# A change to a kernel

A Trainium2 kernel in raw Bass. Each change is traced through the code before it is run; then its result is given, and at the end why.

## The inputs

From the reference program:

~~~python
kernel_name = 'mk_early_fusion_d1_tok_img512_r4_7e329e'
~~~

The reference program's inputs, by name, type and shape:

~~~text
x: float32 [8, 1, 128, 128]
txt: float32 [8, 128, 128]
L0_tok_W1_w: float32 [128, 256]
L0_tok_W1_b: float32 [128]
L0_tok_W1_sw: float32 [128, 256]
L0_tok_W1_sb: float32 [128]
L0_tok_W2_w: float32 [128, 256]
L0_tok_W2_b: float32 [128]
L0_tok_W2_sw: float32 [128, 256]
L0_tok_W2_sb: float32 [128]
L0_tok_W3_w: float32 [128, 128]
L0_tok_W3_b: float32 [128]
L0_tok_eps_in1: float32 [256]
L0_tok_eps_out1: float32 [128]
L0_tok_eps_in2: float32 [256]
L0_tok_eps_out2: float32 [128]
L0_attn_Wq: float32 [128, 256]
L0_attn_bq: float32 [256]
L0_attn_Wk: float32 [128, 256]
L0_attn_bk: float32 [256]
L0_attn_Wv: float32 [128, 128]
L0_attn_bv: float32 [128]
L0_ffn_gate_w: float32 [8, 128]
L0_ffn_w1: float32 [8, 512, 128]
L0_ffn_w2: float32 [8, 128, 512]
L0_ffn_w3: float32 [8, 512, 128]
L0_ffn_sw1: float32 [512, 128]
L0_ffn_sw2: float32 [128, 512]
~~~

## The kernel

This version passes the check below. Parts that the changes do not touch are left out, as marked.

~~~python
import math
import numpy as np
import concourse.bass as bass
from concourse import mybir
from contextlib import ExitStack
B, IMG_SIDE, PATCH = 8, 128, 16
SIDE = IMG_SIDE // PATCH
N_IMG, N_TXT = SIDE * SIDE, 128
SEQ = N_IMG + N_TXT
D = 128
T = B * SEQ // 128
PAIRS = B // 2
TJ = 3
PT = TJ * 128
HEADS, DH = 8, 16
HS = 2 * HEADS
HSC = 8
LAM = 0.5
KC = PATCH * PATCH // 128
E, I = 8, 512
IC = I // 128
SLOT_TILES = (B * SEQ + E * 127) // 128
EPS = 1e-5
NPART = 3
Q_PARTS = (0, 1, 2, 0, 1, 0)
K_PARTS = (2, 1, 0, 1, 0, 0)
Q_COPIES = ((48, 0, 32), (80, 0, 16))
K_COPIES = ((48, 16, 32), (80, 32, 16))
SROWS = 16 * len(K_PARTS)
SHALF = SEQ - 128
# ... lines 31 to 33 left out
HB = XW + D
NSEP = 7
# ... lines 36 to 42 stand in the diff
    at, out = 0, {}
    for name, n in cols.items():
        out[name] = slice(at, at + n)
        at += n
    return out, at
def build_kernel(nc, xT, txt, wn, npack, rows, wpack, cpack, w13, w2, out):
    F32, BF16 = mybir.dt.float32, mybir.dt.bfloat16
    I32, U32 = mybir.dt.int32, mybir.dt.uint32
    ALU, ACT, AX = mybir.AluOpType, mybir.ActivationFunctionType, mybir.AxisListType
# ... lines 52 to 57 left out
    with ctx:
        def sb(name, shape, dt=F32):
            return ctx.enter_context(nc.sbuf_tensor(name, shape, dt))
        def sem(name):
            return ctx.enter_context(nc.semaphore(name))
        s_banks = ctx.enter_context(nc.psum_tensor("s_banks", [128, 4, 512], F32))
        bank = [s_banks[:, i, :] for i in range(4)] + [ctx.enter_context(nc.psum_tensor(f"bank{i}", [128, 512], F32)) for i in range(4, 8)]
        NST = 3
        SF = HS * PT // 2
# ... lines 67 to 80 left out
        def W(name):
            return wp_sb[:, WC[name]]
# ... lines 83 to 86 left out
        ident = C("ident")
# ... lines 88 to 90 left out
        wq_s = sb("wq_s", [128, 2 * D])
        hv = sb("hv", [128, T])
        wt = free_k[:, 2048:2304].rearrange("p (c n) -> p c n", c=KC)
        w1n = free_k[:, 2304:2560].rearrange("p (c n) -> p c n", c=KC)
# ... lines 95 to 102 stand in the diff
        gm = free_q[:, 1024:1536]
        ex = free_q[:, 1536:2048]
# ... lines 105 to 109 left out
        stats = sb("stats", [128, T, 6])
        mv = sb("mv", [128, T, 2])
        ve = sb("ve", [128, T])
        rstd = sb("rstd", [128, T])
        ln_u = sb("ln_u", [128, T])
        ln_b = sb("ln_b", [128, T])
        NF = 4
        NW = 3
        f_ring = sb("f_ring", [128, NF, PT])
        r1, r1v = sb("r1", [128, PT]), sb("r1v", [128, PT])
        parts = sb("parts", [128, NF, NPART, PT], BF16)
# ... lines 121 to 123 left out
        q_st, k_st = [[stacks[:, (2 * i + m) * 2 * SF:(2 * i + m + 1) * 2 * SF].rearrange("p (g t) -> p g t", g=HS) for i in range(NST)] for m in range(2)]
        vaug = sb("vaug", [128, T, HEADS, 32])
        smax = sb("smax", [128, 2, TJ, HS])
        mx_r = sb("mx_r", [128, TJ, HSC])
        mx_s = sb("mx_s", [128, 2, TJ, NPART, HSC], BF16)
# ... lines 129 to 135 stand in the diff
        o2 = sb("o2", [128, TJ * D])
        lg = sb("lg", [128, T, E])
# ... lines 138 to 181 left out
        assert spaces["stack"][1] <= 2 * SF and spaces["exp"][1] <= 2 * GH * 2 * SEQ
# ... lines 183 to 189 stand in the diff
        dve_step, pool_step = sem("dve_step"), sem("pool_step")
        diag_done, eo_mm = sem("diag_done"), sem("eo_mm")
        noisy = sem("noisy")
        tok_mm = sem("tok_mm")
        inner_done, mr_done, rec_done = sem("inner_done"), sem("mr_done"), sem("rec_done")
        ex_done = sem("ex_done")
        act_done = sem("act_done")
        h_mm = sem("h_mm")
        hn_ready, hn_act = sem("hn_ready"), sem("hn_act")
# ... lines 199 to 201 left out
        bq_done = sem("bq_done")
        misc_ready = sem("misc_ready")
        out_read = sem("out_read")
        f_done = sem("f_done")
        hi_done, mid_done = sem("hi_done"), sem("mid_done")
        split_done = [sem(f"split_done{i}") for i in range(NF)]
        part_ld = [[sem(f"part_ld{i}{c}") for c in range(2)] for i in range(NST)]
        stack_ld = [[sem(f"stack_ld{i}{c}") for c in range(2)] for i in range(NST)]
        max_ld = [[sem(f"max_ld{i}{c}") for c in range(2)] for i in range(NST)]
        init_done = sem("init_done")
        late_max = [sem(f"late_max{i}") for i in range(3)]
# ... lines 213 to 219 stand in the diff
        st_ready, exp_done = sem("st_ready"), sem("exp_done")
# ... lines 221 to 234 left out
        CASTS = 3
# ... lines 236 to 244 stand in the diff
            outs = [("out", p - 1, j) for j in range(TJ)] if p >= 1 else []
# ... lines 246 to 251 left out
        misc_no = {item: n for n, item in enumerate(misc_order)}
        SH_BANKS = (0, 2, 3, 4, 5)
        last_bank = 6 + misc_no[("hnT", 0, 3)] % 2
        SY_BANKS = (13 - last_bank, last_bank, 0)
        UP_BANKS, XT_BANK, Y_BANKS, RANK_BANK = ((2, 3), (4, 5)), 1, (6, 7), 1
# ... lines 257 to 272 stand in the diff
        ORDER = (0, 2, 1)
        def batches(j):
            return {0: [(0, 128, 0)], 1: [(0, SHALF, 0), (SHALF, 128 - SHALF, 1)], 2: [(0, 128, 1)]}[j]
        def copies(n):
# ... lines 277 to 292 stand in the diff
            h_txt = h[:, :, :].rearrange("p (a j) d -> p a j d", j=TJ)
            txt_v = txt.rearrange("(a j) n d -> n a j d", j=2)
            sp.dma_start(np_sb[:, :], npack).then_inc(ld_np, 16)
            sp.dma_start(c_sb[:, 0:256], cpack[:, 0:256]).then_inc(ld_id, 16)
            sp.dma_start(wn_sb, wn).then_inc(ld_wn, 16)
# ... lines 298 to 300 left out
            sp.dma_start(c_sb[:, 256:CN], cpack[:, 256:CN]).then_inc(ld_c, 16)
            sp.dma_start(wp_sb[:, :], wpack).then_inc(ld_wp, 16)
            sp.dma_start(rows_sb[:, :, :], rows.to_broadcast([128, 2, 128])).then_inc(ld_rows, 16)
            for j in range(2):
                sp.dma_start(h_txt[:, 1:PAIRS, 2 * j, :], txt_v[:, 1:PAIRS, j, :]).then_inc(ld_txt[1], 16)
# ... lines 306 to 326 stand in the diff
                for st, copies in ((q_st[b], Q_COPIES), (k_st[b], K_COPIES)):
                    for to, at, n in copies:
                        sp.dma_start(st[to:to + n, HSC * ch:HSC * (ch + 1), :], st[at:at + n, HSC * ch:HSC * (ch + 1), :]).then_inc(stack_ld[b][ch], 16)
# ... lines 330 to 351 stand in the diff
                gather_parts(p, 1)
                copy_blocks(p, 1)
                if p == 2:
                    sp.wait_ge(zero_done, 1)
                    sp.dma_start(hx_dram[0:1, :], empty[0:1, 0:XW]).then_inc(rows_st, 16)
# ... lines 357 to 375 left out
            for tc in range(3):
                sp.wait_ge(sh_add, tc + 1)
                sp.dma_start(hb_v[:, 4 * tc:4 * tc + 4, XW:HB], h[:, 4 * tc:4 * tc + 4, :]).then_inc(base_st, 16)
        @block.gpsimd
        def _(pool):
            steps = [0]
            def link(ins):
# ... lines 383 to 405 stand in the diff
                link(pool.tensor_tensor(r1[:, :], f, pr[:, 0, :], ALU.subtract))
                pool.tensor_scalar(pr[:, 1, :], r1[:, :], 1.0, 0.0, ALU.mult, ALU.add).then_inc(mid_done, 1)
                pool.wait_ge(mid_done, r - ACT_SPLITS + 1)
                pool.tensor_tensor(pr[:, 2, :], r1[:, :], pr[:, 1, :], ALU.subtract).then_inc(split_done[r % NF], 1)
                pool.wait_ge(split_done[r % NF], r // NF + 1)
# ... lines 411 to 419 left out
            link(pool.tensor_scalar(hnj[:, :, 0, D], hnj[:, :, 0, D], 1.0, float(N_IMG), ALU.mult, ALU.add))
            link(pool.tensor_scalar(hnj[0:N_IMG, :, 1, D], hnj[0:N_IMG, :, 1, D], 1.0, -float(N_TXT), ALU.mult, ALU.add))
# ... lines 422 to 449 stand in the diff
            def load_late_max(p, ch):
                pool.wait_ge(mx_evac, 2 * p + ch + 1)
                if p >= NST:
                    pool.wait_ge(st_ready, TJ * HEADS * (p - NST + 1))
# ... lines 454 to 489 left out
                pool.wait_ge(stored[i], 16 * len(range(i, SLOT_TILES, NY)))
# ... lines 491 to 505 stand in the diff
                act.wait_ge(lnb_done, k)
                for t in ts:
                    act.activation(hn[:, t, 0:D], h[:, t, :], ACT.Identity, bias=ln_b[:, t:t + 1], scale=rstd[:, t:t + 1]).then_inc(hn_act, 1)
            def copy_hnT(n):
                if n >= PAIRS:
                    act.wait_ge(misc_ready, misc_no[("hnT", 0, n - PAIRS)] + 1)
                else:
                    act.wait_ge(tr_done, copies(n))
                c = PT * (n % PAIRS)
                src = mbank(("hnT", 0, n - PAIRS)) if n >= PAIRS else bank[(5, 4)[n % 2]]
                act.activation(hnT[:, c:c + PT], src[:, 0:PT], ACT.Copy).then_inc(hnT_done, 1)
# ... lines 517 to 520 left out
            def copy_hnT0_img():
                act.wait_ge(tr_done, 2)
# ... lines 523 to 563 stand in the diff
                act.wait_ge(av_done, 3 * (half + 1))
                if half >= 2 and half % 2 == 0 and bb == 0:
# ... lines 566 to 610 stand in the diff
                for hd in range(HEADS):
# ... lines 612 to 660 left out
        def _(dve):
# ... lines 662 to 666 left out
            def step(ins):
                steps[0] += 1
                ins.then_inc(dve_step, 1)
                return steps[0]
            def rsqrt_steps(y, v, u):
                yield dve.tensor_scalar(y.bitcast(I32), v.bitcast(I32), -0.5, float(0x5F3759DF), ALU.mult, ALU.add)
                for _ in range(3):
                    yield dve.tensor_tensor(u, v, y, ALU.mult)
                    yield dve.scalar_tensor_tensor(u, u, -0.5, y, ALU.mult, ALU.mult)
                    yield dve.scalar_tensor_tensor(y, u, 1.5, y, ALU.add, ALU.mult)
# ... lines 677 to 699 left out
            def ln_bias(sl):
                dve.scalar_tensor_tensor(ln_b[:, sl], mv[:, sl, 0], -1.0, rstd[:, sl], ALU.mult, ALU.mult).then_inc(lnb_done, 1)
# ... lines 702 to 705 left out
            def norm_steps(sl):
                n = step(dve.tensor_scalar(ve[:, sl], mv[:, sl, 1], EPS, None, ALU.add))
                yield
                dve.wait_ge(dve_step, n)
                for ins in rsqrt_steps(rstd[:, sl], ve[:, sl], ln_u[:, sl]):
                    n = step(ins)
                    yield
                    dve.wait_ge(dve_step, n)
            for m, (bb, ss) in enumerate((("b1", "sb1"), ("b2", "sb2"))):
# ... lines 715 to 720 stand in the diff
                for kc in range(KC):
                    n = step(dve.scalar_tensor_tensor(wt[:, kc, :], bank[6][:, 128 * m:128 * (m + 1)], noise[:, 2 * m + kc:2 * m + kc + 1],
# ... lines 723 to 751 left out
            def image_tokens(i):
                a0, n = ((0, 1), (1, 1), (2, PAIRS - 2))[i]
                dve.wait_ge(h_mm, i + 1)
                pb = peb[:, :].rearrange("p (a d) -> p a d", a=1).to_broadcast([128, n, D])
                src = bank[5] if i == 2 else bank[4]
                at = D * (2 * i if i < 2 else 1)
                return step(dve.tensor_tensor(hj[:, a0:a0 + n, 1, :], src[:, at:at + n * D].rearrange("p (a d) -> p a d", a=n), pb, ALU.add))
            def take_v(p):
                item = ("proj", p, 4)
                dve.wait_ge(misc_ready, misc_no[item] + 1)
# ... lines 762 to 772 stand in the diff
                dve.wait_ge(s_ready, g + 1)
                if p >= 2 and g % (TJ * HEADS) == 0:
# ... lines 775 to 777 left out
            def split_steps(p, ch):
# ... lines 779 to 783 left out
                src = smax[:, p % 2, :, HSC * ch:HSC * (ch + 1)]
# ... lines 785 to 818 left out
                def wide(ap):
                    return ap.rearrange("p (t a) -> p t a", a=1).to_broadcast([128, n, E])
# ... lines 821 to 841 left out
            def ln_scale(t0, t1):
                ln_rstd(slice(t0, t1))
# ... lines 844 to 850 stand in the diff
            n = step(dve.tensor_tensor(peb[:, :], C("pe"), rows_sb[:, 0, :], ALU.add))
            next(norm_txt, None)
            dve.wait_ge(dve_step, n)
            def image_norm():
# ... lines 855 to 859 left out
                dve.wait_ge(dve_step, n)
                n = step(dve.bn_aggr(mv[:, 1, :], stats[:, 1, :]))
# ... lines 862 to 878 stand in the diff
            text = text_steps()
# ... lines 880 to 902 stand in the diff
                n = step(dve.scalar_tensor_tensor(inner[:, c], tok_bank(2, 0), bn_[:, 0:1], inner[:, c], ALU.add, ALU.mult))
                yield
                dve.wait_ge(dve_step, n)
# ... lines 906 to 949 stand in the diff
                        for i in range(TJ):
# ... lines 951 to 955 left out
                        if hd % 4 == 3:
                            splitting = split_steps(p + 1, hd // 4)
# ... lines 958 to 1057 left out
        def _(pe):
# ... lines 1059 to 1065 left out
            def gates(i, m):
                c = GROUPS[i]
                pe.wait_ge(ld_xr if i else ld_x, 16)
                pe.wait_ge(noisy, m + 2)
                for kc in range(KC):
                    ins = pe.matmul(tok_bank(i, m), (w1n, w2n)[m][:, kc, :], x_sb[:, kc, c], start=(kc == 0), stop=(kc == KC - 1))
                ins.then_inc(tok_mm, 1)
            def image_tokens(i):
                pe.wait_ge(act_done, i + 1)
                pe.wait_ge(ld_wp, 16)
                for a in ((0,), (1,), range(2, PAIRS))[i]:
                    dst = bank[5][:, D * (a - 1):D * a] if i == 2 else bank[4][:, 2 * D * a:2 * D * a + D]
                    ins = pe.matmul(dst, g_sb[:, 128 * a:128 * (a + 1)], W("w3"), start=True, stop=True)
                ins.then_inc(h_mm, 1)
            def transposes(n):
                if n == 1:
# ... lines 1082 to 1088 stand in the diff
                    pe.wait_ge(hnT_done, copies(n - 2))
                if n >= PAIRS:
                    wait_bank(("hnT", 0, n - PAIRS))
                dst = mbank(("hnT", 0, n - PAIRS)) if n >= PAIRS else bank[(5, 4)[n % 2]]
# ... lines 1093 to 1100 left out
            def transposes0_img():
                pe.wait_ge(hn_ready, 3)
# ... lines 1103 to 1121 stand in the diff
                n = misc_no[item]
                if n >= 2:
                    pe.wait_ge(*evacuated(misc_order[n - 2]))
            def proj(p, n):
                tok = slice(PT * p, PT * (p + 1))
                pe.wait_ge(hnT_done, copies(p))
                item = ("proj", p, n)
                wait_bank(item)
                if n < 4:
                    pe.matmul(mbank(item)[:, 0:PT], weight_of(n), hnT[:, tok], start=True, stop=True).then_inc(misc_ready, 1)
                    return
# ... lines 1133 to 1152 stand in the diff
            def score(p, hd, i):
                g = TJ * (HEADS * p + hd) + i
# ... lines 1155 to 1164 left out
            def max_rows(p, ch):
                item = ("max", p, ch)
                pe.wait_ge(cast_done, CASTS)
                pe.wait_ge(mx_split, 2 * p + ch + 1)
                wait_bank(item)
                for j in range(TJ):
                    ins = pe.matmul(mbank(item)[0:NPART * HSC, 128 * j:128 * (j + 1)], mx_s[:, ch, j, :, :].rearrange("p s g -> p (s g)"), ident_b[:, :],
                                    start=True, stop=True)
                ins.then_inc(misc_ready, 1)
            def score_t(p, hd, i):
                g = TJ * (HEADS * p + hd) + i
# ... lines 1176 to 1182 stand in the diff
                    pe.wait_ge(s_max, TJ * HEADS)
# ... lines 1184 to 1272 left out
            gates(0, 0)
            gates(0, 1)
# ... lines 1275 to 1320 stand in the diff
                for hd in range(HEADS):
# ... lines 1322 to 1452 left out
    npack = np.concatenate([n[k] for k in N_COLS], axis=1)
    rows = np.stack([g("tok_W3_b"), g("attn_bv")])[None]
# ... lines 1455 to 1481 left out
~~~

## The check

Each version is built for the chip and then run in the instruction-level simulator with its race detector on. The run must end, and the outputs must be finite and agree with the reference within bounds. A version can fail by a data race, a semaphore race, a deadlock, NaN or inf, wrong values, a read of memory that it has not written, or a refusal by the build. The simulator fills memory that was never written with NaN and refuses most reads of bytes that still belong to an earlier tile.

## Change 1, to the kernel above

~~~diff
--- before.py
+++ after.py
@@ -36,7 +36,7 @@
 T_EARLY = 6
 NO_TOKEN = 4096.0
 GROUPS = (slice(0, 2 * N_IMG), slice(2 * N_IMG, 4 * N_IMG), slice(4 * N_IMG, B * N_IMG))
-LN_FIRST, LN_TEXT, LN_LAST = (3, 4, 5), (6, 8, 9, 11), (7, 10)
+LN_FIRST, LN_REST = (3, 4, 5), (6, 7, 8, 9, 10, 11)
 MISH_TOP = (math.exp(20.0) + 2.0) * math.exp(20.0)
 N_COLS = dict(ei1=KC, ei2=KC, eo1=1, eo2=1, b1=1, sb1=1, b2=1, sb2=1, bq=2, bk=2)
 def columns(cols):
@@ -95,8 +95,8 @@
         w2n = free_k[:, 2560:2816].rearrange("p (c n) -> p c n", c=KC)
         bn_ = sb("bn_", [128, 2])
         bq4 = sb("bq4", [128, 2])
-        bqw4 = sb("bqw4", [128, 2, 2])
-        bw = sb("bw", [128, 2, 4])
+        bw, bqw4, bkw = [sb(n, [128, w]) for n, w in (("bw", 4), ("bqw4", 2), ("bkw", 4))]
+        rows_of = sb("rows_of", [128, 2])
         peb = sb("peb", [128, 128])
         g_sb = free_q[:, 0:512]
         inner = free_q[:, 512:1024]
@@ -129,7 +129,14 @@
         mx_p = sb("mx_p", [NPART * HSC, 2, PT], BF16)
         GH = TJ * HEADS // 2
         p_ring = sb("p_ring", [128, 2, GH, 2, SEQ])
-        qk_wide = p_ring[:, 0, :, :, :].rearrange("p g s q -> p (g s q)")[:, 0:2 * (HS // 4) * PT].rearrange("p (m u t) -> p m u t", m=2, u=HS // 4)
+        EARLY_Q = 2 * PT
+        EARLY_K = EARLY_Q + HS // 4 * PT
+        early = p_ring[:, 0, :, :, :].rearrange("p g s q -> p (g s q)")
+        q_rows = early[:, 0:EARLY_Q].rearrange("p (c t) -> p c t", c=2)
+        k_rows = early[:, EARLY_Q:EARLY_K].rearrange("p (u t) -> p u t", u=HS // 4)
+        wq_rows, wk_rows = [early[:, EARLY_K + 256 * m:EARLY_K + 256 * (m + 1)].rearrange("p (c n) -> p c n", c=2) for m in range(2)]
+        early_parts = p_ring[:, 1, :, :, :].rearrange("p g s q -> p (g s q)")[:, 0:4 * NPART * PT // 2].bitcast(BF16)\
+            .rearrange("p (n s t) -> p n s t", n=4, s=NPART)
         oT = sb("oT", [128, 2, 2, PT])
         rs = sb("rs", [128, TJ, HS])
         o1 = sb("o1", [128, TJ, HS, DH])
@@ -183,7 +190,7 @@
         ld_x, ld_xr, ld_wn, ld_rows, ld_wp, ld_c, ld_id, ld_np = [sem(f"ld_{n}") for n in ("x", "xr", "wn", "rows", "wp", "c", "id", "np")]
         ld_txt = [sem("ld_txt0"), sem("ld_txt1")]
         cast_done = sem("cast_done")
-        bw_zero, ld_bw = sem("bw_zero"), sem("ld_bw")
+        ld_bw, rows_done, w_rows_done = sem("ld_bw"), sem("rows_done"), sem("w_rows_done")
         wq_done = sem("wq_done")
         wide_done, rest_done, hi_act, mid_act = [sem(n) for n in ("wide_done", "rest_done", "hi_act", "mid_act")]
         w_ld, w_cp = sem("w_ld"), sem("w_cp")
@@ -213,7 +220,7 @@
         def max_loaded(p, ch):
             i = 2 * (p - 2) + ch - 1
             return (late_max[i], 16) if i >= 0 else (max_ld[p % NST][ch], 16)
-        ones_done = sem("ones_done")
+        ones_done, ones_late = sem("ones_done"), sem("ones_late")
         v_done = sem("v_done")
         s_ready, s_max = sem("s_ready"), sem("s_max")
         mx_evac, mx_split = sem("mx_evac"), sem("mx_split")
@@ -236,9 +243,8 @@
         STACK_DMAS = len(Q_COPIES) + len(K_COPIES)
         def proj_items(p):
             return [("proj", p, n) for n in range(5)]
-        WIDE = [("wide", u, m) for u in range(HS // 4) for m in range(2)]
-        ROWS0 = [("proj", 0, n) for n in range(5)]
-        misc_order = WIDE[0:2] + ROWS0[0:1] + WIDE[2:4] + ROWS0[1:4] + WIDE[4:6] + ROWS0[4:5] + proj_items(1)[0:2] + WIDE[6:8] + [("max", 0, 0)] + proj_items(1)[2:5]
+        ROWS0 = [("rows", c, m) for c in range(2) for m in range(2)]
+        misc_order = ROWS0[0:2] + proj_items(0)[0:2] + ROWS0[2:4] + proj_items(1)[0:2] + proj_items(0)[2:5] + proj_items(1)[2:4] + [("max", 0, 0), ("proj", 1, 4)]
         for p in range(PAIRS):
             ahead = proj_items(p + 2) if p + 2 < PAIRS else []
             misc_order += ahead[0:2] + [("max", p, 1)] + ahead[2:5]
@@ -257,16 +263,26 @@
         LAST_UP = [UP_BANKS[1][(SLOT_TILES - 1 + i) % 2] for i in range(2)]
         TURN_HEADS = (3, 4, 7)
         OUT_HEADS = (3, 3, 4)
+        TURNS0 = (0, 1, 4, 5, 2, 3, 6, 7)
+        ACT_SPLITS = len(TURNS0)
+        def turn(r):
+            return TURNS0.index(r) if r < ACT_SPLITS else r
+        def parts_of(r):
+            k = turn(r)
+            return early_parts[:, k - NF, :, :] if NF <= k < ACT_SPLITS else parts[:, k % NF, :, :]
+        def slot_sent(r):
+            was = TURNS0[r - ACT_SPLITS] if r < ACT_SPLITS + NF else r - NF
+            return part_ld[was // 4 % NST][was % 4 // 2], 16 * 2 * NPART * (was // 4 // NST + 1)
         def av_head(half):
             return 2 if half == 2 * PAIRS - 2 else 4 * (half % 2) + 3
         def mbank(item):
             return bank[6 + misc_no[item] % 2]
         def evacuated(item):
             kind, p, n = item
-            if kind == "wide":
-                return wide_done, 2 * p + n + 1
+            if kind == "rows":
+                return wide_done, 3 * p + (3 if n else 1)
             if kind == "proj":
-                return (f_done, 4 * p + n + 1) if n < 4 else (v_done, p + 1)
+                return (f_done, turn(4 * p + n) + 1) if n < 4 else (v_done, p + 1)
             if kind == "hnT":
                 return hnT_done, copies(PAIRS + n)
             return (mx_evac, 2 * p + n + 1) if kind == "max" else (out_read, TJ * p + n + 1)
@@ -277,16 +293,14 @@
             return n + 2
         def tok_bank(i, m):
             if i == 2:
-                return bank[5][:, 256 * m:256 * (m + 1)]
+                return bank[(5, 0)[m]][:, 0:256]
             return bank[2 * i + m][:, 0:128]
-        ACT_SPLITS = 8
         def hi_of(r):
-            return (hi_act, r + 1) if r < ACT_SPLITS else (hi_done, r - ACT_SPLITS + 1)
+            return (hi_act, turn(r) + 1) if r < ACT_SPLITS else (hi_done, r - ACT_SPLITS + 1)
         def mid_of(r):
-            return (mid_act, r + 1) if r < ACT_SPLITS else (mid_done, r - ACT_SPLITS + 1)
-        def pair0_tile(g):
-            u, i = divmod(g, 2 * TJ)
-            return u, 2 * u + i % 2, i // 2
+            return (mid_act, turn(r) + 1) if r < ACT_SPLITS else (mid_done, r - ACT_SPLITS + 1)
+        def low_of(r):
+            return split_done[turn(r) % NF], turn(r) // NF + 1
         block = ctx.enter_context(nc.Block())
         @block.sync
         def _(sp):
@@ -306,21 +320,19 @@
             def ones_rows(b):
                 v = k_st[b][SROWS:SROWS + NPART, :, :].rearrange("p g t -> p (g t)").rearrange("p (a c) -> p a c", c=128)
                 o = ones_b[SROWS:SROWS + NPART, :].rearrange("p (a c) -> p a c", a=1).to_broadcast([NPART, HS * PT // 128, 128])
-                sp.dma_start(v, o).then_inc(ones_done, 16)
+                sp.dma_start(v, o).then_inc(ones_done if b < 2 else ones_late, 16)
             def gather_parts(p, ch):
                 b = p % NST
                 if p >= NST:
                     sp.wait_ge(st_ready, TJ * HEADS * (p - NST + 1))
-                for m, st, order in ((0, q_st[b], Q_PARTS), (1, k_st[b], K_PARTS)):
+                todo = [(part, m) for m in range(2) for part in range(NPART)]
+                for part, m in sorted(todo) if p < 2 else todo:
+                    st, order = ((q_st[b], Q_PARTS), (k_st[b], K_PARTS))[m]
                     r = 4 * p + 2 * ch + m
-                    for part in range(NPART):
-                        j = order.index(part)
-                        if part < 2:
-                            sp.wait_ge(*(hi_of, mid_of)[part](r))
-                        else:
-                            sp.wait_ge(split_done[r % NF], r // NF + 1)
-                        sp.dma_start(st[16 * j:16 * (j + 1), HSC * ch:HSC * (ch + 1), :].rearrange("p g t -> p (g t)"),
-                                     parts[:, r % NF, part, :]).then_inc(part_ld[b][ch], 16)
+                    j = order.index(part)
+                    sp.wait_ge(*(hi_of, mid_of, low_of)[part](r))
+                    sp.dma_start(st[16 * j:16 * (j + 1), HSC * ch:HSC * (ch + 1), :].rearrange("p g t -> p (g t)"),
+                                 parts_of(r)[:, part, :]).then_inc(part_ld[b][ch], 16)
             def copy_blocks(p, ch):
                 b = p % NST
                 sp.wait_ge(part_ld[b][ch], 16 * 2 * NPART * (p // NST + 1))
@@ -330,22 +342,27 @@
             sp.wait_ge(cast_done, CASTS)
             ones_rows(0)
             ones_rows(1)
-            for ch in range(2):
-                gather_parts(0, ch)
-                copy_blocks(0, ch)
-            sp.wait_ge(h_mm, 3)
-            ones_rows(2)
             def load_max(p, ch):
                 sp.wait_ge(mx_evac, 2 * p + ch + 1)
                 if p >= NST:
                     sp.wait_ge(st_ready, TJ * HEADS * (p - NST + 1))
                 sp.dma_start(q_st[p % NST][SROWS:SROWS + NPART, HSC * ch:HSC * (ch + 1), :].rearrange("p g t -> p (g t)"), mx_p[:, ch, :])\
                     .then_inc(max_ld[p % NST][ch], 16)
-            for ch in range(2):
-                gather_parts(1, ch)
-                copy_blocks(1, ch)
+            gather_parts(0, 0)
+            gather_parts(1, 0)
+            copy_blocks(0, 0)
+            copy_blocks(1, 0)
+            gather_parts(0, 1)
+            load_max(0, 0)
+            gather_parts(1, 1)
+            copy_blocks(0, 1)
+            load_max(0, 1)
+            copy_blocks(1, 1)
+            sp.wait_ge(h_mm, 3)
+            ones_rows(2)
             for p in range(2, PAIRS):
-                load_max(p - 2, 1)
+                if p > 2:
+                    load_max(p - 2, 1)
                 gather_parts(p, 0)
                 copy_blocks(p, 0)
                 load_max(p - 1, 0)
@@ -383,23 +400,24 @@
                 steps[0] += 1
                 ins.then_inc(pool_step, 1)
                 pool.wait_ge(pool_step, steps[0])
-            pool.memset(bw[:, :, :], 0.0).then_inc(bw_zero, 1)
             pool.memset(vaug[:, :, :, DH + 1:32], 0.0).then_inc(init_done, 1)
             pool.memset(vaug[:, :, :, DH:DH + 1], 1.0).then_inc(init_done, 1)
             pool.memset(one8[:, :], 1.0).then_inc(init_done, 1)
             link(pool.memset(empty[:, :], 0.0))
             pool.memset(empty[:, D:XW], NO_TOKEN).then_inc(zero_done, 1)
             pool.wait_ge(zero_done, 1)
-            def rest(r):
-                pool.wait_ge(hi_act, r + 1)
-                pool.tensor_tensor(f_ring[:, r % NF, :], f_ring[:, r % NF, :], parts[:, r % NF, 0, :], ALU.subtract).then_inc(rest_done, 1)
-            def low(r):
-                pool.wait_ge(rest_done, r + 1)
-                pool.wait_ge(mid_act, r + 1)
-                pool.tensor_tensor(parts[:, r % NF, 2, :], f_ring[:, r % NF, :], parts[:, r % NF, 1, :], ALU.subtract).then_inc(split_done[r % NF], 1)
+            def rest(k):
+                f = f_ring[:, k % NF, :]
+                pool.wait_ge(hi_act, k + 1)
+                pool.tensor_tensor(f, f, parts_of(TURNS0[k])[:, 0, :], ALU.subtract).then_inc(rest_done, 1)
+            def low(k):
+                pr = parts_of(TURNS0[k])
+                pool.wait_ge(rest_done, k + 1)
+                pool.wait_ge(mid_act, k + 1)
+                pool.tensor_tensor(pr[:, 2, :], f_ring[:, k % NF, :], pr[:, 1, :], ALU.subtract).then_inc(split_done[k % NF], 1)
             def split(r):
                 pool.wait_ge(f_done, r + 1)
-                pool.wait_ge(part_ld[(r // 4 - 1) % NST][r % 4 // 2], 16 * 2 * NPART * ((r // 4 - 1) // NST + 1))
+                pool.wait_ge(*slot_sent(r))
                 f, pr = f_ring[:, r % NF, :], parts[:, r % NF, :, :]
                 pool.tensor_scalar(pr[:, 0, :], f, 1.0, 0.0, ALU.mult, ALU.add).then_inc(hi_done, 1)
                 pool.wait_ge(hi_done, r - ACT_SPLITS + 1)
@@ -422,28 +440,32 @@
             link(pool.tensor_scalar(vals[:, :, 1], C("token"), C("token")[:, 0:1], None, ALU.subtract))
             link(pool.tensor_tensor(vals[:, :, 0], C("token"), vals[:, :, 1], ALU.subtract))
             pool.tensor_scalar(vals[:, :, 0], vals[:, :, 0], 1.0, 1.0, ALU.mult, ALU.add).then_inc(ids_done, 1)
+            pool.wait_ge(ld_wp, 16)
+            for c in range(2):
+                for w, name, by in ((wq_rows, "wq", DH ** -0.5), (wk_rows, "wk", 1.0)):
+                    src = W(name)[:, 128 * c:128 * (c + 1)].rearrange("p (d l a) -> p a l d", l=2, a=4)
+                    dst = w[:, c, :].rearrange("p (a l d) -> p a l d", a=4, l=2)
+                    for l in range(2):
+                        pool.tensor_scalar(dst[:, :, l, :], src[:, :, l, :], by, 0.0, ALU.mult, ALU.add).then_inc(w_rows_done, 1)
             last = GROUPS[2]
-            for r in range(2):
-                rest(r)
-            low(0)
             pool.wait_ge(ex_done, 3)
             link(pool.tensor_scalar(gm[:, last], ex[:, last], 1.0, 2.0, ALU.mult, ALU.add))
             link(pool.tensor_tensor(mu[:, last], gm[:, last], ex[:, last], ALU.mult))
             link(pool.tensor_scalar(mu[:, last], mu[:, last], MISH_TOP, 0.0, ALU.min, ALU.add))
             pool.tensor_scalar(mr[:, last], mu[:, last], 1.0, 2.0, ALU.mult, ALU.add).then_inc(mr_done, 1)
-            for r in range(2, 4):
-                rest(r)
-                low(r - 1)
-            low(3)
+            for k in range(2):
+                rest(k)
+            for k in range(2):
+                low(k)
             pool.wait_ge(rec_done, 1)
             link(pool.tensor_tensor(mu[:, last], mu[:, last], ex[:, last], ALU.mult))
             pool.tensor_tensor(g_sb[:, last], mu[:, last], inner[:, last], ALU.mult).then_inc(act_done, 1)
             pool.wait_ge(act_done, 3)
-            rest(4)
-            for r in range(5, ACT_SPLITS):
-                rest(r)
-                low(r - 1)
-            low(ACT_SPLITS - 1)
+            for k in range(2, ACT_SPLITS, 2):
+                rest(k)
+                rest(k + 1)
+                low(k)
+                low(k + 1)
             pool.wait_ge(split_done[(ACT_SPLITS - 1) % NF], 2)
             for r in range(ACT_SPLITS, 4 * PAIRS):
                 split(r)
@@ -491,15 +513,16 @@
         @block.scalar
         def _(act):
             act.dma_start(x_sb[:, :, GROUPS[0]], xT[:, :, GROUPS[0]]).then_inc(ld_x, 16)
-            act.wait_ge(bw_zero, 1)
             at = NC_["bq"].start
-            biases = npack.rearrange("(d l a) n -> a d l n", l=2, a=4)
+            biases = npack.rearrange("(d l a) n -> a l d n", l=2, a=4)
             for a in range(4):
-                act.dma_start(bw[32 * a:32 * a + DH, :, :], biases[a][:, :, at:at + 4]).then_inc(ld_bw, 16)
-            def exp_gate(i):
+                act.dma_start(bw[32 * a:32 * (a + 1), :], biases[a][:, :, at:at + 4]).then_inc(ld_bw, 16)
+            def exp_half(i):
                 c = GROUPS[i]
-                act.wait_ge(tok_mm, 2 * i + 1 + (i == 2))
+                act.wait_ge(tok_mm, 2 * i + 1)
                 act.activation(ex[:, c], tok_bank(i, 0), ACT.Exp, bias=bn_[:, 0:1]).then_inc(ex_done, 1)
+            def inner_half(i):
+                c = GROUPS[i]
                 act.wait_ge(tok_mm, 2 * i + 2)
                 act.activation(inner[:, c], tok_bank(i, 1), ACT.Identity, bias=bn_[:, 1:2]).then_inc(inner_done, 1)
             def normalise(ts, k):
@@ -523,41 +546,41 @@
                 act.activation(hnT[:, 128:256], bank[4][:, 128:256], ACT.Copy).then_inc(hnT_done, 1)
             def bias_of(n):
                 return N("bk")[:, n // 2:n // 2 + 1] if n % 2 else bq4[:, n // 2:n // 2 + 1]
-            def evac_wide(u, m):
-                act.wait_ge(misc_ready, misc_no[("wide", u, m)] + 1)
-                bias = bw[:, u % 2, 2 + u // 2:3 + u // 2] if m else bqw4[:, u % 2, u // 2:u // 2 + 1]
-                act.activation(qk_wide[:, m, u, :], mbank(("wide", u, m))[:, 0:PT], ACT.Identity, bias=bias).then_inc(wide_done, 1)
-            def hi(r):
-                act.wait_ge(f_done, r + 1)
-                if r >= NF:
-                    act.wait_ge(part_ld[0][r % 4 // 2], 16 * 2 * NPART)
-                act.activation(parts[:, r % NF, 0, :], f_ring[:, r % NF, :], ACT.Copy).then_inc(hi_act, 1)
-            def mid(r):
-                act.wait_ge(rest_done, r + 1)
-                act.activation(parts[:, r % NF, 1, :], f_ring[:, r % NF, :], ACT.Copy).then_inc(mid_act, 1)
+            def evac_rows(c, m, l=0):
+                item = ("rows", c, m)
+                act.wait_ge(misc_ready, misc_no[item] + 1)
+                src = mbank(item)[:, 0:PT]
+                if m == 0:
+                    act.activation(q_rows[:, c, :], src, ACT.Identity, bias=bqw4[:, c:c + 1]).then_inc(wide_done, 1)
+                else:
+                    act.activation(k_rows[:, 2 * c + l, :], src, ACT.Identity, bias=bkw[:, 2 * c + l:2 * c + l + 1], scale=rows_of[:, l:l + 1]).then_inc(wide_done, 1)
+            def hi(k):
+                act.wait_ge(f_done, k + 1)
+                act.activation(parts_of(TURNS0[k])[:, 0, :], f_ring[:, k % NF, :], ACT.Copy).then_inc(hi_act, 1)
+            def mid(k):
+                act.wait_ge(rest_done, k + 1)
+                act.activation(parts_of(TURNS0[k])[:, 1, :], f_ring[:, k % NF, :], ACT.Copy).then_inc(mid_act, 1)
             def evac_proj(p, n):
-                r = 4 * p + n
+                k = turn(4 * p + n)
                 item = ("proj", p, n)
                 act.wait_ge(misc_ready, misc_no[item] + 1)
-                act.wait_ge(split_done[r % NF], r // NF)
-                act.activation(f_ring[:, r % NF, :], mbank(item)[:, 0:PT], ACT.Identity, bias=bias_of(n)).then_inc(f_done, 1)
+                act.wait_ge(split_done[k % NF], k // NF)
+                act.activation(f_ring[:, k % NF, :], mbank(item)[:, 0:PT], ACT.Identity, bias=bias_of(n)).then_inc(f_done, 1)
             def evac_max(p, ch):
                 item = ("max", p, ch)
                 act.wait_ge(misc_ready, misc_no[item] + 1)
                 if p >= 1:
                     act.wait_ge(*max_loaded(p - 1, ch))
                 act.activation(mx_p[:, ch, :], mbank(item)[0:NPART * HSC, 0:PT], ACT.Copy).then_inc(mx_evac, 1)
-                if p + ch >= 1:
-                    return
-                act.wait_ge(mx_evac, 2 * p + ch + 1)
-                act.dma_start(q_st[p % NST][SROWS:SROWS + NPART, HSC * ch:HSC * (ch + 1), :].rearrange("p g t -> p (g t)"), mx_p[:, ch, :])\
-                    .then_inc(max_ld[p % NST][ch], 16)
             def exp(p, hd, i):
                 g = TJ * (HEADS * p + hd) + i
                 act.wait_ge(st_ready, g + 1)
                 half = g // GH
                 if half >= 2:
                     act.wait_ge(av_done, 3 * (half - 1))
+                elif g == GH:
+                    for q in range(2):
+                        act.wait_ge(part_ld[q][1], 16 * 2 * NPART)
                 act.activation(p_ring[:, half % 2, TJ * (hd % 4) + ORDER[i], :, :], bank[2 + g % 2][:, 0:2 * SEQ].rearrange("p (s q) -> p s q", s=2),
                                ACT.Exp).then_inc(exp_done, 1)
             def evac_av(half, bb):
@@ -566,45 +589,46 @@
                     act.wait_ge(misc_ready, misc_no[("out", half // 2 - 1, TJ - 1)] + 1)
                 act.activation(oT[:, half % 2, :, SEQ * bb:SEQ * (bb + 1)],
                                bank[4 + bb][:, 0:2 * SEQ].rearrange("p (s q) -> p s q", s=2), ACT.Copy).then_inc(av_free[bb], 1)
-            exp_gate(0)
+            exp_half(0)
+            inner_half(0)
             act.wait_ge(ld_wp, 16)
             act.activation(wq_s[:, :], W("wq"), ACT.Copy, scale=DH ** -0.5).then_inc(wq_done, 1)
-            exp_gate(1)
+            exp_half(1)
+            inner_half(1)
+            exp_half(2)
             copy_hnT0_txt()
+            inner_half(2)
             copy_hnT0_img()
-            act.wait_ge(bq_done, 2)
-            def f_hi(r):
-                evac_proj(r // 4, r % 4)
-                hi(r)
-            evac_wide(0, 0)
-            evac_wide(0, 1)
+            act.wait_ge(bq_done, 3)
+            act.wait_ge(rows_done, 1)
+            def f_hi(k):
+                evac_proj(TURNS0[k] // 4, TURNS0[k] % 4)
+                hi(k)
+            evac_rows(0, 0)
+            evac_rows(0, 1, 0)
+            evac_rows(0, 1, 1)
             f_hi(0)
-            evac_wide(1, 0)
-            evac_wide(1, 1)
             f_hi(1)
             mid(0)
-            exp_gate(2)
+            evac_rows(1, 0)
+            mid(1)
+            evac_rows(1, 1, 0)
+            evac_rows(1, 1, 1)
+            copy_hnT(1)
             f_hi(2)
-            mid(1)
             f_hi(3)
             mid(2)
-            evac_wide(2, 0)
             mid(3)
-            evac_wide(2, 1)
-            copy_hnT(1)
             f_hi(4)
             f_hi(5)
             mid(4)
-            evac_wide(3, 0)
             mid(5)
-            evac_wide(3, 1)
-            evac_max(0, 0)
             f_hi(6)
             f_hi(7)
             mid(6)
             mid(7)
-            normalise(LN_TEXT, 1)
-            normalise(LN_LAST, 2)
+            evac_max(0, 0)
+            normalise(LN_REST, 1)
             copy_hnT(2)
             copy_hnT(3)
             for p in range(PAIRS):
@@ -715,6 +739,7 @@
                 ins = dve.scalar_tensor_tensor(bn_[:, m:m + 1], N(ss), noise[:, 4 + m:5 + m], N(bb), ALU.mult, ALU.add)
             ins.then_inc(noisy, 1)
             dve.tensor_scalar(bq4[:, :], N("bq"), DH ** -0.5, None, ALU.mult).then_inc(bq_done, 1)
+            dve.tensor_reduce(rows_of[:, :], ident.rearrange("p (a l d) -> p l a d", a=4, l=2), AX.XY, ALU.add).then_inc(rows_done, 1)
             dve.wait_ge(ld_wn, 16)
             dve.wait_ge(eo_mm, 1)
             def noisy_weights(m, wdst, beside=iter(())):
@@ -762,11 +787,10 @@
                 bv = rows_sb[:, 1:2, :].rearrange("p a (h d) -> p a h d", d=DH).to_broadcast([128, TJ, HEADS, DH])
                 dve.tensor_tensor(vaug[:, TJ * p:TJ * (p + 1), :, 0:DH], mbank(item)[:, 0:PT].rearrange("p (j h d) -> p j h d", j=TJ, d=DH),
                                   bv, ALU.add).then_inc(v_done, 1)
-            def row_max0(g):
-                u, hd, i = pair0_tile(g)
-                dve.wait_ge(s_ready, g + 1)
-                a = 2 * (g % 2)
-                dve.tensor_reduce(smax[:, 0, ORDER[i], 2 * hd:2 * hd + 2], s_banks[:, a:a + 2, 0:SEQ], AX.X, ALU.max, negate=True).then_inc(s_max, 1)
+            def row_max0(k):
+                u, i = divmod(k, TJ)
+                dve.wait_ge(s_ready, 2 * (k + 1))
+                dve.tensor_reduce(smax[:, 0, ORDER[i], 4 * u:4 * u + 4], s_banks[:, :, 0:SEQ], AX.X, ALU.max, negate=True).then_inc(s_max, 2)
             def row_max(p, hd, i):
                 g = TJ * (HEADS * p + hd) + i
                 j = ORDER[i]
@@ -844,7 +868,10 @@
                 ln_apply(range(t0, t1))
             mish(0, norm_txt)
             dve.wait_ge(ld_bw, 16 * 4)
-            dve.tensor_scalar(bqw4[:, :, :], bw[:, :, 0:2], DH ** -0.5, None, ALU.mult).then_inc(bq_done, 1)
+            dve.wait_ge(rows_done, 1)
+            dve.tensor_scalar(bqw4[:, :], bw[:, 0:2], DH ** -0.5, None, ALU.mult).then_inc(bq_done, 1)
+            dve.tensor_tensor(bkw[:, :].rearrange("p (c l) -> p c l", c=2), bw[:, 2:4].rearrange("p (c l) -> p c l", l=1).to_broadcast([128, 2, 2]),
+                              rows_of[:, :].rearrange("p (c l) -> p c l", c=1).to_broadcast([128, 2, 2]), ALU.mult).then_inc(bq_done, 1)
             next(norm_txt, None)
             dve.wait_ge(ld_rows, 16)
             dve.wait_ge(ld_c, 16)
@@ -862,17 +889,16 @@
                 yield
                 dve.wait_ge(dve_step, n)
                 yield from norm_steps(slice(1, 2))
-            TEXT = (3, 5) + LN_TEXT
             def text_steps():
                 yield from norm_txt
                 for t in (0, 2):
                     yield ln_apply((t,))
-                dve.wait_ge(ld_txt[1], 32)
-                for t in TEXT:
+            def stats_steps(ts):
+                for t in ts:
                     n = step(dve.bn_stats(stats[:, t, :], h[:, t, :]))
                     yield
                 dve.wait_ge(dve_step, n)
-                for t in TEXT:
+                for t in ts:
                     n = step(dve.bn_aggr(mv[:, t, :], stats[:, t, :]))
                     yield
                 dve.wait_ge(dve_step, n)
@@ -880,23 +906,20 @@
             for _ in image_norm():
                 next(text, None)
             ln_apply((1,))
-            mish(1, text)
             for _ in text:
+                pass
+            mish(1)
+            dve.wait_ge(ld_txt[1], 32)
+            for _ in stats_steps((3, 5)):
                 pass
             def pair1_norm():
                 n = image_tokens(1)
                 yield
                 dve.wait_ge(dve_step, n)
-                n = step(dve.bn_stats(stats[:, 4, :], h[:, 4, :]))
-                yield
-                dve.wait_ge(dve_step, n)
-                n = step(dve.bn_aggr(mv[:, 4, :], stats[:, 4, :]))
-                yield
-                dve.wait_ge(dve_step, n)
-                yield from norm_steps(slice(TJ, T))
+                yield from stats_steps((4,))
+                yield from norm_steps(slice(TJ, 2 * TJ))
                 for t in LN_FIRST:
                     yield ln_apply((t,))
-                yield ln_bias(slice(TJ, T))
             def last_factor():
                 c = GROUPS[2]
                 dve.wait_ge(inner_done, 3)
@@ -906,44 +929,37 @@
                 dve.wait_ge(mr_done, 1)
                 yield dve.reciprocal(ex[:, c], mr[:, c]).then_inc(rec_done, 1)
             def last_norm_steps():
-                sl = slice(7, 11, 3)
                 n = image_tokens(2)
                 yield
                 dve.wait_ge(dve_step, n)
-                for t in LN_LAST:
-                    n = step(dve.bn_stats(stats[:, t, :], h[:, t, :]))
-                yield
-                dve.wait_ge(dve_step, n)
-                for t in LN_LAST:
-                    n = step(dve.bn_aggr(mv[:, t, :], stats[:, t, :]))
-                yield
-                dve.wait_ge(dve_step, n)
-                n = step(dve.tensor_scalar(ve[:, sl], mv[:, sl, 1], EPS, None, ALU.add))
-                yield
-                dve.wait_ge(dve_step, n)
-                for ins in rsqrt_steps(rstd[:, sl], ve[:, sl], ln_u[:, sl]):
-                    n = step(ins)
-                    yield
-                    dve.wait_ge(dve_step, n)
-                yield ln_bias(sl)
-            splitting, pair1, last_mish, last_norm = iter(()), pair1_norm(), last_factor(), last_norm_steps()
-            for a in range(TJ * HEADS):
-                row_max0(a)
-                for _ in range(3):
-                    next(pair1, None)
-                if a in (4, 7):
-                    next(last_mish)
-                if a == 9:
+                yield from stats_steps((7, 10))
+                yield from norm_steps(slice(2 * TJ, T))
+                yield ln_bias(slice(2 * TJ, T))
+            for _ in pair1_norm():
+                pass
+            splitting, last_mish, rest_text, last_norm = iter(()), last_factor(), stats_steps((6, 8, 9, 11)), last_norm_steps()
+            for k in range(TJ * HEADS // 2):
+                row_max0(k)
+                if k == 0:
+                    for _ in last_mish:
+                        pass
+                for _ in range(4 if 1 <= k <= 2 else 0):
+                    next(rest_text, None)
+                if k == 3:
+                    for _ in rest_text:
+                        pass
+                if k == 6:
                     take_v(0)
-                if a == TJ * HEADS - 2:
-                    take_v(1)
-                next(splitting, None)
-                for _ in range((a >= GH + 2) + (a >= GH + 3)):
+                for _ in range(2):
+                    next(splitting, None)
+                for _ in range((0, 0, 0, 0, 5, 4, 0, 2, 3, 4, 4, 0)[k]):
                     next(last_norm, None)
-                if (a + 1) % GH == 0:
-                    splitting = split_steps(0, a // GH)
+                if k == GH // 2 - 1:
+                    splitting = split_steps(0, 0)
             for _ in last_norm:
                 pass
+            take_v(1)
+            splitting = split_steps(0, 1)
             for p in range(PAIRS):
                 for hd in range(HEADS):
                     if p + 1 < PAIRS:
@@ -1082,7 +1098,7 @@
                     pe.wait_ge(hn_ready, 2 * TJ)
                     pe.wait_ge(hnT_done, 2)
                 elif n < PAIRS:
-                    pe.wait_ge(hn_act, len(LN_TEXT) + n - 1)
+                    pe.wait_ge(hn_act, TJ * (n - 1))
                 else:
                     pe.wait_ge(hn_ready, TJ * (n - PAIRS + 3))
                 if n == 3:
@@ -1103,19 +1119,16 @@
                 pe.transpose(bank[4][:, 128:256], hn[:, 1, 0:D], ident).then_inc(tr_done, 1)
             def weight_of(n):
                 return (W("wk") if n % 2 else wq_s)[:, 128 * (n // 2):128 * (n // 2) + 128]
-            def wide(u, m, tiles=range(TJ)):
-                item = ("wide", u, m)
+            def rows(c, m, tiles=range(TJ)):
+                item = ("rows", c, m)
                 if tiles[0] == 0:
                     wait_bank(item)
                 pe.wait_ge(hnT_done, 2 if 1 in tiles else 1)
-                pe.wait_ge(wq_done, 1)
-                w = (W("wk") if m else wq_s[:, :]).rearrange("p (c d g) -> p c d g", c=2, d=DH)
+                pe.wait_ge(w_rows_done, 8)
                 dst = mbank(item)[:, 0:PT].rearrange("p (j t) -> p j t", j=TJ)
                 src = hnT[:, 0:PT].rearrange("p (j t) -> p j t", j=TJ)
                 t = slice(tiles[0], tiles[-1] + 1, tiles[-1] - tiles[0] if len(tiles) == 2 else 1)
-                for a in range(4):
-                    slot = 4 * u + a
-                    ins = pe.matmul(dst[32 * a:32 * a + DH, t, :], w[:, slot // HSC, :, slot % HSC], src[:, t, :], start=True, stop=True)
+                ins = pe.matmul(dst[:, t, :], (wk_rows if m else wq_rows)[:, c, :], src[:, t, :], start=True, stop=True)
                 if 1 in tiles:
                     ins.then_inc(misc_ready, 1)
             def wait_bank(item):
@@ -1133,20 +1146,20 @@
                 for j in range(TJ):
                     ins = pe.matmul(mbank(item)[:, 128 * j:128 * (j + 1)], hnT[:, PT * p + 128 * j:PT * p + 128 * (j + 1)], W("wv"), start=True, stop=True)
                 ins.then_inc(misc_ready, 1)
-            def score0(g):
-                u, hd, i = pair0_tile(g)
+            def score0(k):
+                u, i = divmod(k, TJ)
                 j = ORDER[i]
-                if g < 2:
-                    pe.wait_ge(act_done, g + 1)
+                if k == 0:
+                    pe.wait_ge(act_done, 2)
+                    pe.wait_ge(inner_done, 3)
                 else:
-                    pe.wait_ge(s_max, g - 1)
-                pe.wait_ge(wide_done, 2 * u + 2)
-                for s in range(2):
-                    a = 32 * (2 * (g % 2) + s)
-                    for r0, rn, bb in batches(j):
-                        ins = pe.matmul(bank[2 * (g % 2) + s][r0:r0 + rn, 0:SEQ], qk_wide[a:a + DH, 0, u, 128 * j + r0:128 * j + r0 + rn],
-                                        qk_wide[a:a + DH, 1, u, SEQ * bb:SEQ * (bb + 1)], start=True, stop=True, tile_position=(a, r0))
-                ins.then_inc(s_ready, 1)
+                    pe.wait_ge(s_max, 2 * k)
+                pe.wait_ge(wide_done, 3 * (u // 2) + u % 2 + 2)
+                for r0, rn, bb in batches(j):
+                    for a in range(4):
+                        ins = pe.matmul(bank[a][r0:r0 + rn, 0:SEQ], q_rows[32 * a:32 * (a + 1), u // 2, 128 * j + r0:128 * j + r0 + rn],
+                                        k_rows[32 * a:32 * (a + 1), u, SEQ * bb:SEQ * (bb + 1)], start=True, stop=True, tile_position=(32 * a, r0))
+                ins.then_inc(s_ready, 2)
             def stacked(p, ch):
                 pe.wait_ge(part_ld[p % NST][ch], 16 * 2 * NPART * (p // NST + 1))
                 pe.wait_ge(stack_ld[p % NST][ch], 16 * STACK_DMAS * (p // NST + 1))
@@ -1176,7 +1189,9 @@
                 j = ORDER[i]
                 if g % GH == 0:
                     pe.wait_ge(*max_loaded(p, hd // 4))
-                    pe.wait_ge(ones_done, 16 * NST)
+                    pe.wait_ge(ones_done, 16 * 2)
+                    if p >= 2:
+                        pe.wait_ge(ones_late, 16)
                 if p == 0 and g % GH == 0:
                     stacked(0, hd // 4)
                 if g == 0:
@@ -1275,46 +1290,39 @@
             gates(1, 0)
             gates(1, 1)
             image_tokens(0)
+            gates(2, 0)
             transposes0_txt()
-            wide(0, 0, (0, 2))
+            gates(2, 1)
             transposes0_img()
-            wide(0, 1, (0, 2))
-            wide(0, 0, (1,))
-            wide(0, 1, (1,))
+            rows(0, 0, (0, 2))
+            rows(0, 1, (0, 2))
+            rows(0, 0, (1,))
+            rows(0, 1, (1,))
             image_tokens(1)
             proj(0, 0)
-            for k in range(TJ * HEADS // 2):
-                score0(2 * k)
-                score0(2 * k + 1)
-                if k == 0:
-                    wide(1, 0)
-                    wide(1, 1)
-                elif k == 1:
-                    proj(0, 1)
-                    gates(2, 0)
+            score0(0)
+            proj(0, 1)
+            rows(1, 0)
+            rows(1, 1)
+            transposes(1)
+            proj(1, 0)
+            for k in range(1, TJ * HEADS // 2):
+                score0(k)
+                if k == 1:
+                    proj(1, 1)
                 elif k == 2:
-                    gates(2, 1)
                     proj(0, 2)
                 elif k == 3:
+                    image_tokens(2)
                     proj(0, 3)
-                    wide(2, 0)
                 elif k == 4:
-                    wide(2, 1)
                     proj(0, 4)
-                elif k == 5:
-                    transposes(1)
-                    proj(1, 0)
-                elif k == 6:
-                    proj(1, 1)
-                    wide(3, 0)
+                elif k in (5, 6):
+                    proj(1, k - 3)
                 elif k == 7:
-                    wide(3, 1)
-                    image_tokens(2)
+                    max_rows(0, 0)
                 elif k == 8:
-                    max_rows(0, 0)
-                    proj(1, 2)
-                elif k < 11:
-                    proj(1, k - 6)
+                    proj(1, 4)
             transposes(2)
             transposes(3)
             for p in range(PAIRS):
~~~

### Trace

1. Hunks in order.
- LN_TEXT and LN_LAST merge into LN_REST.
- bw becomes [128,4]; bkw and rows_of are new.
- qk_wide is replaced by q_rows, k_rows, wq_rows and wk_rows in p_ring half 0, and early_parts is added in half 1.
- rows_done, w_rows_done and ones_late are new; bw_zero is gone.
- misc_order (banks 6/7), TURNS0, parts_of, slot_sent and evacuated change.
- tok_bank(2,1) moves from bank 5 to bank 0.
- SP gathers are reordered, take over load_max(0,0) and issue load_max(0,1) earlier.
- Pool builds row weights and pairs its rest/low.
- ACT gets split gates, evac_rows and one normalise.
- DVE takes four-bank row maxima and a new interleave.
- PE gets rows(), a four-bank score0 and a new order.

2. Sizes. A p_ring half is 12*2*192 = 4608 fp32. EARLY_Q = 768, EARLY_K = 768+1536 = 2304, and the two weight areas end at 2816. early_parts takes 4*3*384/2 = 2304 fp32, or 4608 bf16, which matches n=4, s=3, t=384. Everything fits.

3. Bias DMA. The destination `bw[32 * a:32 * (a + 1), :]` is [32,4] and the source is [2,16,4]. Does the unequal rank matter? The unchanged max load sends mx_p [24,384] into [3,3072], so equal counts in order are an accepted form. Partition 32a+16l+d receives row 8d+4l+a. All 128 partitions are covered, so the removed memset leaves no hole.

4. Head layout. The old code used slot 4u+a, chunk u//2, column 8d + 4(u%2)+a. The new one splits a chunk as (d l a) and stores (a l d), with u = 2c+l. rows_of[p,l] sums ident over a and d, giving 1 where (p//16)%2 == l. k_rows[2c+l] is scaled by it, with bias bkw = bk[c]*rows_of[l]. The 32-row product therefore keeps only the wanted 16 rows. The Q weight and bias both carry DH**-0.5. The values agree.

5. Readiness. Pool waits ld_wp and makes 2*2*2 = 8 increments; PE waits w_rows_done 8. bq_done counts bq4, bqw4, bkw = 3, and ACT waits 3 and rows_done 1. DVE waits rows_done before bkw reads rows_of. The new reduce reads ident; the DVE waits before it, on ld_id or otherwise, are in omitted lines, so that ordering stays open.

6. misc_order by number: rows00=0, rows01=1, proj00=2, proj01=3, rows10=4, rows11=5, proj10=6, proj11=7, proj02=8, proj03=9, proj04=10, proj12=11, proj13=12, max00=13, proj14=14. PE issues exactly this order. wide_done targets are 1, 3, 4, 6, matching one Q and two K evacuations per chunk. proj10 waits wide_done 4, proj11 waits 6, proj02 waits f_done turn(4)+1 = 3, proj04 waits turn(2)+1 = 5, max00 waits turn(6)+1 = 7. ACT's f_hi order is r = 0,1,4,5,2,3,6,7. The counts meet.

7. Score banks. Row tile a writes only bank[a]. The Trainium skill's PSUM page forbids different row tiles in one bank at once; here they are apart. K rows 32a..32a+31 and columns at r0 = 0 or 64 fit the tile position. score0(0) waits act_done 2 and inner_done 3, freeing banks 0 to 3, gates(2,1) in bank 0 included. score0(k) waits s_max 2k. Twelve increments of 2 give 24, the later target. u=1 (k=3) waits wide_done 3, u=2 waits 5, u=3 waits 6.

8. Gate banks. gates(2,1) overwrites bank 0, whose first gate data is consumed before act_done 1, which image_tokens(0) awaits earlier on PE. exp_half(2) now waits only tok_mm 5, and the second half lies in another bank, so it does not collide with bank 5. DVE reads bank 5 again in last_factor, and image_tokens(2) waits act_done 3 before reusing it. Could transposes0_txt write bank 5 after gates(2,0)? Its destination is in omitted lines; the printed image part uses bank 4 columns 128:256. This one stays open.

9. Does the PE/DVE/Pool loop close? DVE k=0 runs last_factor: inner_done 3 and mr_done 1, the latter from ex_done 3, which ACT gives before its copies. Pool then runs rest/low 0 and 1, needing mid_act 2. ACT reaches that after evac_rows(1,0), whose matmul waits f_done 1 for its bank. PE's image_tokens(2) at k=3 gets act_done 3, and DVE asks for h_mm 3 at k=4. proj13 at k=6 waits v_done 1, supplied by take_v(0) after row_max0(6). No cycle.

10. max_rows(0,0) sits after score0(7), while row_max0(8) needs score0(8). The DVE split therefore must finish in the four `next(splitting)` calls of k=6 and 7. Before, six were available. The body is omitted; Pool's printed three-part split takes four instructions (hi, remainder, mid, low), so four calls can suffice. Its input is complete: k=0..5 give s_max 12 and columns 0:8.

11. Part slots. Turns 4..7 use early_parts and 0..3 use parts, so no reuse occurs among the first eight. split(8) and (9) wait part_ld[0][0] at 96; split(10) and (11) wait part_ld[1][0] at 96, the true holders r=4,5. f_ring reuse waits split_done k//4. Half 1 is overwritten by exp at g=12, after part_ld[0][1] and part_ld[1][1] reach 96, exactly r = 2,3,6,7. Half 0 is overwritten after st_ready, behind all score0 matmuls; the Trainium skill says matmuls complete in program order.

12. SP order. load_max(0,0) waits mx_evac 1, reached with no need of gather_parts(1,1). load_max(0,1) waits mx_evac 2. Items 15 and 16 before it need split slots of turns 4 and 5 and v_done 2, none from the blocked SP work. copy_blocks(1,0) is already issued and only copy_blocks(1,1) is behind; pair 1 heads 4+ use it, and max(0,1) is ordered early among the pair-0 items. p=2 skips the duplicate and p=3 loads (1,1). ones_done reaches 32; ones_late 16 is awaited from p=2. Stack 2 is still filled only after h_mm 3.

13. Norms. stats 3,5 then 4 feed slice(3,6), and 6,8,9,11 then 7,10 feed slice(6,12). rest_text is drained at k=3, before last_norm starts at k=4. One ln_bias gives lnb_done 1, matching normalise(…,1). hn_act targets 3 and 6 match order 6..11. transposes(1) gets hn_ready 6 from pair1_norm, now complete before the DVE loop.

14. No printed line gives a fault. Open are the text transposes' bank, the ident wait and the four split calls. The riskiest new access is exp overwriting early_parts, closed by `act.wait_ge(part_ld[q][1], 16 * 2 * NPART)`. A pass is forecast, with bank 5 the main reserve.

Verdict before the run: it passes the check (chance of passing: 72 in 100).

### Result

The version passed the check.

## Why change 1 passed

A near version failed with a data race:

~~~text
PsumBankConflict: PSUM bank conflict (core 0): PE WRITE(bank5) and the earlier Activation READ(bank5) both use PSUM bank 5, partitions 0-31, and nothing orders them: the earlier instruction is Activation instruction #11 and engine PE is only synchronized with Activation instructions through #7.
Prior Instruction I-664 : ACT Activation wait:S[tok_mm]>=5 out=[dt.float32@stacks_set+14080:[[18432, 128], [1, 256]]] in=[dt.float32@bank5_set:[[512, 128], [1, 256]], dt.float32@bn__set:[[2, 128], [1, 1]], 1, 0] func=ActivationFunctionType.Exp  update:S[ex_done]++1
[cut]
~~~

From that version to this one:

~~~diff
--- before.py
+++ after.py
@@ -294,5 +294,5 @@
         def tok_bank(i, m):
             if i == 2:
-                return bank[5][:, 256 * m:256 * (m + 1)]
+                return bank[(5, 0)[m]][:, 0:256]
             return bank[2 * i + m][:, 0:128]
         def hi_of(r):
@@ -1152,4 +1152,5 @@
                 if k == 0:
                     pe.wait_ge(act_done, 2)
+                    pe.wait_ge(inner_done, 3)
                 else:
                     pe.wait_ge(s_max, 2 * k)
@@ -1190,5 +1191,6 @@
                     pe.wait_ge(*max_loaded(p, hd // 4))
                     pe.wait_ge(ones_done, 16 * 2)
-                    pe.wait_ge(ones_late, 16 if p >= 2 else 0)
+                    if p >= 2:
+                        pe.wait_ge(ones_late, 16)
                 if p == 0 and g % GH == 0:
                     stacked(0, hd // 4)
~~~

The change splits the ACT gate. The old `act.wait_ge(tok_mm, 2 * i + 1 + (i == 2))` made the third Exp wait for `tok_mm` 6, so both gate halves in bank 5 were already written. `exp_half(2)` now waits for 5, while PE goes on to `gates(2, 1)`.

In the near version both halves lay in `bank[5][:, 256 * m:256 * (m + 1)]`. The message shows the Exp with `wait:S[tok_mm]>=5` reading 256 columns of bank 5. PE then writes bank 5, ordered with ACT only through #7. The PE instruction is cut from the message; `gates(2, 1)` is the likely one.

The rule, from the message and the Trainium skill's PSUM page, is that two engines need an order per bank and quadrant. Disjoint columns do not help.

`return bank[(5, 0)[m]][:, 0:256]` puts the second half in bank 0. `image_tokens(0)` has already waited for `act_done` 1, which should end bank 0's first use; the `mish` body is left out.

Bank 0 is also score bank 0, so `score0(0)` must come after `inner_half(2)` has read it. The added `pe.wait_ge(inner_done, 3)` states this directly. The printed wait for `wide_done` 2 already implies it, because ACT runs `evac_rows` after `inner_half(2)` in its in-order queue. No run with bank 0 and without the added wait is shown. The `ones_late` edit concerns no bank.

On a chip. No chip run of this version is shown, and a pass in the simulator leaves that open.

The trace in hindsight. The forecast was right. Steps 7 and 8 decided it: bank 0 is free before `score0(0)`, which `inner_done` 3 states and `wide_done` 2 already implies, and the second gate half lies apart from bank 5. Recounted: `tok_mm` 5, `s_max` 24, `part_ld` 96 and the `misc_order` waits all hold. Step 14 ranked the `early_parts` overwrite as riskiest; the near failure was in the gate banks, though it did keep bank 5 as its main reserve. Step 10 guessed the length of `split_steps` from Pool's split, and steps 5 and 8 left the `ident` wait and the text transposes' bank open. The pass settles all three for the simulator only.

To carry over. When a combined wait on two matmul groups is split so that a reader starts after the first, check that the second group waits for that read or writes another PSUM quadrant or bank. Then check that this bank's next writer waits for the moved read.
